# Weight bias and zero rows filled by DMA instead of memsets, and a reordered tail for the last two batches

A Trainium2 kernel in raw Bass, reviewed for correctness before it was run.

## The reference

~~~python
import numpy as np
import jax
import jax.numpy as jnp
def _softmax(x, axis=-1):
    return jax.nn.softmax(x, axis=axis)
def _gelu(x):
    return jax.nn.gelu(x, approximate=True)
def _silu(x):
    return jax.nn.silu(x)
def _sigmoid(x):
    return jax.nn.sigmoid(x)
def _layernorm(x, axis=-1, eps=1e-05):
    m = jnp.mean(x, axis=axis, keepdims=True)
    v = jnp.var(x, axis=axis, keepdims=True)
    return (x - m) / jnp.sqrt(v + eps)
def _scatter_add(tgt, idx, src, axis=0):
    return tgt.at[idx].add(src)
def _segment_sum(src, seg, n):
    return jax.ops.segment_sum(src, seg, n)
kernel_name = 'mk_sandwich_d1_jaxref_r8_de2e92'
def setup_inputs(seed: int=0):
    np.random.seed(seed)
    _w = jnp.asarray
    def _L0_attn_setup():
        import jax, jax.numpy as jnp
        import numpy as np
        DIM = 128
        HEADS = 16
        DIM_HEAD = 64
        SCALE = DIM_HEAD ** (-0.5)
        def _split_heads(t):
            b, n, _ = t.shape
            return t.reshape(b, n, HEADS, DIM_HEAD).transpose(0, 2, 1, 3)
        key = jax.random.key(seed)
        ks = jax.random.split(key, 7)
        init = lambda k, shape: jax.random.normal(k, shape, dtype=jnp.float32) * shape[0] ** (-0.5)
        return {'x': jax.random.normal(ks[0], (4, 512, DIM), dtype=jnp.float32), 'Wq': init(ks[1], (DIM, HEADS * DIM_HEAD)), 'Wk': init(ks[2], (DIM, HEADS * DIM_HEAD)), 'Wv': init(ks[3], (DIM, HEADS * DIM_HEAD)), 'Wg': init(ks[4], (DIM, HEADS * DIM_HEAD)), 'bg': jnp.zeros((HEADS * DIM_HEAD,), dtype=jnp.float32), 'Wo': init(ks[5], (HEADS * DIM_HEAD, DIM))}
    _L0_attn_in = _L0_attn_setup()
    def _L0_ffn_setup():
        import jax, jax.numpy as jnp
        import numpy as np
        DIM = 128
        def _reference_tuple_inner(x, W_r, W_k, W_v, mu_r, mu_k):
            B, T, C = x.shape
            x_prev = jnp.concatenate([jnp.zeros((B, 1, C), x.dtype), x[:, :-1, :]], axis=1)
            xr = mu_r * x + (1.0 - mu_r) * x_prev
            xk = mu_k * x + (1.0 - mu_k) * x_prev
            r = jax.nn.sigmoid(jnp.einsum('btc,dc->btd', xr, W_r))
            k = jnp.einsum('btc,dc->btd', xk, W_k)
            k_act = jnp.square(jax.nn.relu(k))
            out = r * jnp.einsum('btc,dc->btd', k_act, W_v)
            new_state = x[:, -1, :]
            return (out, new_state)
        key = jax.random.key(seed)
        ks = jax.random.split(key, 6)
        B, T, C = (8, 256, DIM)
        x = jax.random.normal(ks[0], (B, T, C), dtype=jnp.float32)
        s = 1.0 / np.sqrt(C)
        W_r = jax.random.uniform(ks[1], (C, C), jnp.float32, -s, s)
        W_k = jax.random.uniform(ks[2], (C, C), jnp.float32, -s, s)
        W_v = jax.random.uniform(ks[3], (C, C), jnp.float32, -s, s)
        mu_r = jax.random.uniform(ks[4], (C,), jnp.float32)
        mu_k = jax.random.uniform(ks[5], (C,), jnp.float32)
        return {'x': x, 'W_r': W_r, 'W_k': W_k, 'W_v': W_v, 'mu_r': mu_r, 'mu_k': mu_k}
    _L0_ffn_in = _L0_ffn_setup()
    _d = {'L0_attn_x': _L0_attn_in['x'], 'L0_attn_Wq': _L0_attn_in['Wq'], 'L0_attn_Wk': _L0_attn_in['Wk'], 'L0_attn_Wv': _L0_attn_in['Wv'], 'L0_attn_Wg': _L0_attn_in['Wg'], 'L0_attn_bg': _L0_attn_in['bg'], 'L0_attn_Wo': _L0_attn_in['Wo'], 'L0_ffn_W_r': _L0_ffn_in['W_r'], 'L0_ffn_W_k': _L0_ffn_in['W_k'], 'L0_ffn_W_v': _L0_ffn_in['W_v'], 'L0_ffn_mu_r': _L0_ffn_in['mu_r'], 'L0_ffn_mu_k': _L0_ffn_in['mu_k']}
    _x0 = _d['L0_attn_x']
    _d['L0_attn_x'] = jax.random.normal(jax.random.fold_in(jax.random.key(seed), 1), (8, 512, 128), dtype=_x0.dtype)
    del _x0
    return _d
def reference(L0_attn_x, L0_attn_Wq, L0_attn_Wk, L0_attn_Wv, L0_attn_Wg, L0_attn_bg, L0_attn_Wo, L0_ffn_W_r, L0_ffn_W_k, L0_ffn_W_v, L0_ffn_mu_r, L0_ffn_mu_k):
    def _L0_attn_ref(x, Wq, Wk, Wv, Wg, bg, Wo):
        import jax, jax.numpy as jnp
        import numpy as np
        DIM = 128
        HEADS = 16
        DIM_HEAD = 64
        SCALE = DIM_HEAD ** (-0.5)
        def _split_heads(t):
            b, n, _ = t.shape
            return t.reshape(b, n, HEADS, DIM_HEAD).transpose(0, 2, 1, 3)
        q = _split_heads(x @ Wq)
        k = _split_heads(x @ Wk)
        v = _split_heads(x @ Wv)
        g = _split_heads(x @ Wg + bg)
        q = jax.nn.elu(q) + 1.0
        k = jax.nn.elu(k) + 1.0
        g = jax.nn.sigmoid(g)
        kv = jnp.einsum('bhnd,bhne->bhde', k, v)
        k_sum = k.sum(axis=-2)
        z = 1.0 / jnp.clip(jnp.einsum('bhnd,bhd->bhn', q, k_sum), 1e-06)
        out = jnp.einsum('bhnd,bhde->bhne', q * SCALE, kv)
        out = out * z[..., None] * g
        b, h, n, d = out.shape
        out = out.transpose(0, 2, 1, 3).reshape(b, n, h * d)
        return out @ Wo
    def _L0_ffn_ref(x, W_r, W_k, W_v, mu_r, mu_k):
        import jax, jax.numpy as jnp
        import numpy as np
        DIM = 128
        def _reference_tuple_inner(x, W_r, W_k, W_v, mu_r, mu_k):
            B, T, C = x.shape
            x_prev = jnp.concatenate([jnp.zeros((B, 1, C), x.dtype), x[:, :-1, :]], axis=1)
            xr = mu_r * x + (1.0 - mu_r) * x_prev
            xk = mu_k * x + (1.0 - mu_k) * x_prev
            r = jax.nn.sigmoid(jnp.einsum('btc,dc->btd', xr, W_r))
            k = jnp.einsum('btc,dc->btd', xk, W_k)
            k_act = jnp.square(jax.nn.relu(k))
            out = r * jnp.einsum('btc,dc->btd', k_act, W_v)
            new_state = x[:, -1, :]
            return (out, new_state)
        return _reference_tuple_inner(x, W_r, W_k, W_v, mu_r, mu_k)[0]
    x = L0_attn_x
    x = x + _layernorm(_L0_attn_ref(_layernorm(x, axis=-1), L0_attn_Wq, L0_attn_Wk, L0_attn_Wv, L0_attn_Wg, L0_attn_bg, L0_attn_Wo), axis=-1)
    x = x + _layernorm(_L0_ffn_ref(_layernorm(x, axis=-1), L0_ffn_W_r, L0_ffn_W_k, L0_ffn_W_v, L0_ffn_mu_r, L0_ffn_mu_k), axis=-1)
    return x
_drawn_inputs = setup_inputs
def setup_inputs(seed=0):
    import zlib
    import numpy as np
    out = dict(_drawn_inputs(seed))
    spreads = {'L0_attn_bg': (0.0, 0.329)}
    factors = {}
    for name, (base, spread) in spreads.items():
        noise = np.random.default_rng([zlib.crc32(name.encode()), seed]).standard_normal(out[name].shape)
        drawn = base * np.exp(spread * noise) if base else spread * noise
        out[name] = jnp.asarray(drawn.astype(out[name].dtype))
    for name, factor in factors.items():
        out[name] = (out[name] * factor).astype(out[name].dtype)
    return out
~~~

## The kernel before

This version passed the check below.

Parts that the change does not touch are left out, as marked.

~~~python
from contextlib import ExitStack
import numpy as np
import concourse.bass as bass
from concourse import mybir
F32 = mybir.dt.float32
F32R = mybir.dt.float32r
ACT = mybir.ActivationFunctionType
ALU = mybir.AluOpType
P = 128
B, T, C = 8, 512, 128
H, D = 16, 64
HD = H * D
NT = T // P
NC = HD // P
NK = NT * HD // T
HALF = 512
QUAD = 96
PAIRS = NC // 2
DW = 32
KVW = D + 2
YB = 4
RING = 4
A_LAG = 3
WO_LAG = 2
EPS = 1e-5
KV_SCALE = 0.5 * D ** -0.5
def constants():
    p = np.arange(P)
    ident = np.eye(P)
    sel = np.zeros((P, NC, P))
    denmask = np.zeros((P, NC, DW))
    for c in range(NC):
        for head in range(2):
            for copy in range(2):
                col = 2 * (c // 4) + head + 4 * copy
                sel[DW * (c % 4) + col, c, D * head:D * head + D] = 1.0
                denmask[D * head:D * head + D, c, col] = 1.0
    ones_row = np.where(p == C - 1, 1.0, 0.0)[:, None].repeat(2 * H, 1)
    parts = [ident, sel.reshape(P, -1), denmask.reshape(P, -1), ones_row]
    return np.ascontiguousarray(np.concatenate(parts, 1).astype(np.float32))
def sandwich(nc, x, Wq, Wk, Wv, Wg, bg, Wo, W_r, W_k, W_v, mu_r, mu_k, consts, out):
    with ExitStack() as ctx:
        def sb(name, shape, dt=F32):
            return ctx.enter_context(nc.sbuf_tensor(name, shape, dt))
        def sem(name):
            return ctx.enter_context(nc.semaphore(name))
        bank = [ctx.enter_context(nc.psum_tensor(f"bank{i}", [P, HALF], F32)) for i in range(8)]
        ybank = bank[0:YB]
        abank = bank[4:6]
        def kbanks(b):
            return bank[0:4] if isinstance(b, int) and b == 0 else bank[0:2]
        def spare(b, c):
            return c == 0 or isinstance(b, int) and b == B - 1 and c % 2 == 0
        def zbank(b, c):
            return abank[0] if spare(b, c) else bank[2]
        def numbank(b, c):
            return abank[1] if spare(b, c) else bank[3]
        dbank = bank[6]
        sbank = bank[7]
# ... lines 60 to 71 left out
        x_in = sb("x_in", [P, NT, C])
        x_res = sb("x_res", [P, NT, C])
        stats0, mv0 = sb("stats0", [P, NT, 6]), sb("mv0", [P, NT, 6])
        rstd0 = sb("rstd0", [P, NT])
# ... lines 76 to 79 left out
        k = q = sb("kq", [P, NC, T])
        th = o = sb("gate_out", [P, NC, T])
        k_hi, k_lo = sb("k_hi", [P, RING, HALF], F32R), sb("k_lo", [P, RING, HALF], F32R)
        o_hi, o_lo = sb("o_hi", [P, RING, T], F32R), sb("o_lo", [P, RING, T], F32R)
        ktx = sb("ktx", [P, HD])
        kv = sb("kv", [P, NC, P])
        ksum_w = sb("ksum_w", [P, NC, DW])
        den, z = sb("den", [P, T]), sb("z", [P, T], F32R)
        zt_f, zt_hi = sb("zt_f", [P, NT, 4, 4]), sb("zt_hi", [P, NT, 4, 4], F32R)
        zt = sb("zt", [P, NT, 4, DW])
        gz = sb("gz", [P, 2, T])
        tail = sb("tail", [P, 8, T])
        def rows(n):
            return tail[:, n, :].rearrange("p (t c) -> p t c", c=C)
        attn_t, dx, xr, xk, r_t = (tail[:, n, :] for n in range(5))
        n1, x1, x2n = (rows(n) for n in range(5, 8))
        w_f = {n: tail[:, 2 * i:2 * i + 2, :].rearrange("p s n -> p (s n)") for i, n in enumerate("kqgv")}
        w_last = {n: th[:, 2 * i:2 * i + 2, :].rearrange("p s n -> p (s n)") for i, n in enumerate("kqgv")}
        wo_f = gz[:, :, :].rearrange("p s n -> p (s n)")
        stats1, mv1, rstd1 = sb("stats1", [P, NT, 6]), sb("mv1", [P, NT, 6]), sb("rstd1", [P, NT])
        stats2, mv2, rstd2 = sb("stats2", [P, NT, 6]), sb("mv2", [P, NT, 6]), sb("rstd2", [P, NT])
        stats3, mv3, rstd3 = sb("stats3", [P, NT, 6]), sb("mv3", [P, NT, 6]), sb("rstd3", [P, NT])
        nmr2, nmr3 = sb("nmr2", [P, NT]), sb("nmr3", [P, NT])
        x2t = sb("x2t", [P, T + 1])
        k_relu, k_act, mix_t = sb("k_relu", [P, T]), sb("k_act", [P, T]), sb("mix_t", [P, T])
        n3, y_out = sb("n3", [P, NT, C]), sb("y_out", [P, NT, C])
        power = sb("power", [P, NT])
        minus1 = sb("minus1", [P, 1])
        ld_w = {n: sem(f"ld_w{n}") for n in "kqgvo"}
        ld_ident, ld_cst, ld_mix, ld_x, ld_res, st_out = (sem(n) for n in ("ld_ident", "ld_cst", "ld_mix", "ld_x", "ld_res", "st_out"))
        fills, row_fills, w_cent, w_hi_ready, w_lo_ready = sem("fills"), sem("row_fills"), sem("w_cent"), sem("w_hi_ready"), sem("w_lo_ready")
        wk_hi_ready, wk_lo_ready = sem("wk_hi_ready"), sem("wk_lo_ready")
        sel_ready, wv_ready, wm_tr, wm_ready = sem("sel_ready"), sem("wv_ready"), sem("wm_tr"), sem("wm_ready")
        st0, var0, rs0, xn_ready = sem("st0"), sem("var0"), sem("rs0"), sem("xn_ready")
        xnhi_ready, xnlo_ready, xt_tr = sem("xnhi_ready"), sem("xnlo_ready"), sem("xt_tr")
        xthi_ready, xtlo_ready = sem("xthi_ready"), sem("xtlo_ready")
        yk_ready, yq_ready, yg_ready, zb_ready = sem("yk_ready"), sem("yq_ready"), sem("yg_ready"), sem("zb_ready")
        ek_ready, eq_ready, th_ready = sem("ek_ready"), sem("eq_ready"), sem("th_ready")
        k_ready, khi_ready, klo_ready, k_used = sem("k_ready"), sem("khi_ready"), sem("klo_ready"), sem("k_used")
        q_ready, ktx_ready, ktv_ready, kv_ready = sem("q_ready"), sem("ktx_ready"), sem("ktv_ready"), sem("kv_ready")
        ksum_ready, den_ready, den_out, den_tr = sem("ksum_ready"), sem("den_ready"), sem("den_out"), sem("den_tr")
        zt_step, zt_ready, z_tr = sem("zt_step"), sem("zt_ready"), sem("z_tr")
        z_ready, num_ready, gz_ready, o_ready = sem("z_ready"), sem("num_ready"), sem("gz_ready"), sem("o_ready")
        ohi_ready, olo_ready, o_used, at_ready = sem("ohi_ready"), sem("olo_ready"), sem("o_used"), sem("at_ready")
        attn_tr, st1, var1, rs1, n1_ready = sem("attn_tr"), sem("st1"), sem("var1"), sem("rs1"), sem("n1_ready")
        x1_ready, st2, var2, rs2, x2n_ready = sem("x1_ready"), sem("st2"), sem("var2"), sem("rs2"), sem("x2n_ready")
        x2_tr, x2t_ready, dx_ready = sem("x2_tr"), sem("x2t_ready"), sem("dx_ready")
        xr_ready, xk_ready, mr_ready, mk_ready = sem("xr_ready"), sem("xk_ready"), sem("mr_ready"), sem("mk_ready")
        rt_ready, relu_ready, kact_ready, mv_ready = sem("rt_ready"), sem("relu_ready"), sem("kact_ready"), sem("mv_ready")
        last = {n: sem(f"last_{n}") for n in (
            "attn", "attn_tr", "stats", "var", "rstd", "n1", "x1", "x2n", "x2_tr", "x2t", "dx", "xr", "xk",
            "mr", "mk", "r", "relu", "kact", "mv", "mix", "mix_tr", "offsets", "n3", "y")}
        mix_ready, mix_tr, st3, var3 = sem("mix_ready"), sem("mix_tr"), sem("st3"), sem("var3")
        nmr2_ready = sem("nmr2_ready")
        rs3, nmr3_ready, n3_ready, y_ready = sem("rs3"), sem("nmr3_ready"), sem("n3_ready"), sem("y_ready")
        def need(eng, s, b, per, n):
            if isinstance(b, int) and b * per + n <= 0:
                return
            eng.wait_ge(s, b * per + n)
        def tiles(h):
            return slice(NT // 2 * h, NT // 2 * (h + 1))
        def tokens(h):
            return slice(T // 2 * h, T // 2 * (h + 1))
        x_v = x.rearrange("b (t p) c -> b p t c", p=P)
        out_v = out.rearrange("b (t p) c -> b p t c", p=P)
        block = ctx.enter_context(nc.Block())
        @block.sync
        def _(sp):
            def load_centred(n, w, filled):
                top, low = slice(0, QUAD), slice(QUAD, C - 1)
                last_row = w[C - 1:C, :]
                sp.dma_start(w_f[n][top, :], w[top, :]).then_inc(ld_w[n], 16)
                sp.dma_start(w_last[n][top, :], last_row.to_broadcast([QUAD, HD])).then_inc(ld_w[n], 16)
                sp.wait_ge(row_fills, filled)
                sp.dma_start(w_f[n][low, :], w[low, :]).then_inc(ld_w[n], 16)
                sp.dma_start(w_last[n][low, :], last_row.to_broadcast([C - 1 - QUAD, HD])).then_inc(ld_w[n], 16)
            sp.dma_start(x_in[:, :, :], x_v[0]).then_inc(ld_x, 16)
            load_centred("k", Wk, 1)
            load_centred("q", Wq, 2)
            load_centred("g", Wg, 3)
            sp.dma_start(w_f["g"][C - 1:C, :], bg.rearrange("(a n) -> a n", a=1)).then_inc(ld_w["g"], 16)
            load_centred("v", Wv, 4)
            sp.dma_start(wo_f.rearrange("p (j n) -> p j n", j=NC),
                         Wo.rearrange("(j p) n -> p j n", p=P)).then_inc(ld_w["o"], 16)
            for n, w in enumerate((W_r, W_k, W_v)):
                sp.dma_start(wm_raw[:, n, :], w).then_inc(ld_mix, 16)
            for n, m in enumerate((mu_r, mu_k)):
                sp.dma_start(mu[:, n:n + 1], m.rearrange("(c a) -> c a", a=1)).then_inc(ld_mix, 16)
            def body(b, one, two, ahead):
                if ahead:
                    need(sp, xn_ready, b, NT, NT)
                    sp.dma_start(x_in[:, :, :], x_v[b + 1]).then_inc(ld_x, 16)
                if one:
                    need(sp, x1_ready, b, 1, -1)
                    sp.dma_start(x_res[:, :, :], x_v[b - 1]).then_inc(ld_res, 16)
                if two:
                    need(sp, y_ready, b, 1, -1)
                    sp.dma_start(out_v[b - 2], y_out[:, :, :]).then_inc(st_out, 16)
            body(0, False, False, True)
            body(1, True, False, True)
            with sp.Fori(2, B - 1) as b:
                body(b, True, True, True)
            body(B - 1, True, True, False)
            body(B, True, True, False)
            for h in range(2):
                sp.wait_ge(last["y"], h + 1)
                sp.dma_start(out_v[B - 1][:, tiles(h), :], y_out[:, tiles(h), :]).then_inc(st_out, 16)
            sp.wait_ge(st_out, 16 * (B + 1))
        @block.tensor
        def _(pe):
# ... lines 190 to 197 left out
            def transpose_x(b):
                need(pe, xn_ready, b, NT, NT)
                if isinstance(b, int) and b == 0:
                    pe.wait_ge(ld_ident, 16)
                transposes(lambda t: xn[:, t, :]).then_inc(xt_tr, 1)
            def project_k(b, i):
                t, half = i // 2, i % 2
# ... lines 205 to 284 left out
            def numerator(b, c):
# ... lines 286 to 291 left out
                pe.matmul(numbank(b, c)[:, :], kv[:, c, :], q[:, c, :], start=True, stop=True).then_inc(num_ready, 1)
            def project_out(b, c):
                if c == 0:
                    need(pe, z_ready, b, 1, 1)
# ... lines 296 to 311 left out
            def tail_attn(b):
                need(pe, at_ready, b, 1, 1)
                need(pe, n3_ready, b, NT, 0)
                transposes(lambda t: attn_t[:, P * t:P * t + P]).then_inc(attn_tr, 1)
            def tail_x2(b, after):
                need(pe, x2n_ready, b, NT, NT)
                need(pe, xthi_ready, after, 1, 1)
                need(pe, xtlo_ready, after, 1, 1)
                transposes(lambda t: x2n[:, t, :]).then_inc(x2_tr, 1)
            def tail_r(b):
                need(pe, xr_ready, b, 1, 1)
# ... lines 323 to 330 left out
            def tail_mix(b):
                need(pe, mix_ready, b, 1, 1)
                transposes(lambda t: mix_t[:, P * t:P * t + P]).then_inc(mix_tr, 1)
            def outputs_and_k(b, main, one, two):
                for i in range(NK):
                    for c in ((0, 1), ())[i] if i < 2 else (i,):
                        if one:
                            broadcast_z(b - 1, c)
                            numerator(b - 1, c)
                    if main:
                        project_k(b, i)
                    if main and i >= A_LAG:
                        add_ktx(b, i - A_LAG)
                    if one and i >= WO_LAG:
                        project_out(b - 1, i - WO_LAG)
                    if two and i == 1:
                        tail_x2(b - 2, b - 1 if not main else b)
                    if two and i == 4:
                        tail_r(b - 2)
                    if two and i == 5:
                        tail_k(b - 2)
                    if two and i == 6:
                        tail_v(b - 2)
                    if two and i == 7:
                        tail_mix(b - 2)
            def q_and_gate(b, one, ahead):
                first = isinstance(b, int) and b == 0
                if first:
                    pe.wait_ge(w_hi_ready, 1)
                    pe.wait_ge(w_lo_ready, 1)
                for c in range(NC):
                    project_q(b, c)
                    if c < A_LAG:
                        add_ktx(b, NK - A_LAG + c)
                    if one and c < WO_LAG:
                        project_out(b - 1, NC - WO_LAG + c)
                    if c == 4:
                        if first:
# ... lines 369 to 374 left out
                if first:
                    pe.wait_ge(w_hi_ready, 2)
                    pe.wait_ge(w_lo_ready, 2)
                project_g(b, 0)
                denominators(b, 0)
                project_g(b, 1)
                denominators(b, 1)
                for c in range(2, NC):
# ... lines 383 to 387 left out
                    if first and c == 2:
                        pe.wait_ge(ld_mix, 80)
                        for n in range(3):
                            mm = pe.transpose(sbank[:, C * n:C * n + C], wm_raw[:, n, :], ident)
                        mm.then_inc(wm_tr, 1)
                if first:
                    pe.wait_ge(wm_ready, 2)
                    pe.wait_ge(sel_ready, 1)
                    pe.wait_ge(w_hi_ready, 3)
                    pe.wait_ge(w_lo_ready, 3)
                if ahead:
                    if one:
                        need(pe, n1_ready, b, NT, 0)
                    transpose_x(b + 1)
            transpose_x(0)
            outputs_and_k(0, True, False, False)
            q_and_gate(0, False, True)
            outputs_and_k(1, True, True, False)
            q_and_gate(1, True, True)
            with pe.Fori(2, B - 1) as b:
                outputs_and_k(b, True, True, True)
                q_and_gate(b, True, True)
            outputs_and_k(B - 1, True, True, True)
            q_and_gate(B - 1, True, False)
            outputs_and_k(B, False, True, True)
            for c in range(NC - WO_LAG, NC):
                project_out(B - 1, c)
            def transposes_half(dst, src, h, s):
                for t in range(NT)[tiles(h)]:
                    mm = pe.transpose(dst[:, P * t:P * t + P], src(t), ident)
                mm.then_inc(s, 1)
            def product_half(dst, n, src, h, s):
                pe.matmul(dst[:, tokens(h)], wm_t[:, n, :], src[:, tokens(h)], start=True, stop=True).then_inc(s, 1)
            for h in range(2):
                pe.wait_ge(last["attn"], h + 1)
                transposes_half(bank[0 + h], lambda t: attn_t[:, P * t:P * t + P], h, last["attn_tr"])
            for h in range(2):
                pe.wait_ge(last["x2n"], h + 1)
                transposes_half(bank[2 + h], lambda t: x2n[:, t, :], h, last["x2_tr"])
            for h in range(2):
                pe.wait_ge(last["xk"], h + 1)
                product_half(bank[4 + h], 1, xk, h, last["mk"])
                if h == 1:
                    pe.wait_ge(n3_ready, (B - 1) * NT)
                pe.wait_ge(last["xr"], h + 1)
                product_half(bank[6 + h], 0, xr, h, last["mr"])
# ... lines 434 to 440 left out
        def _(act):
# ... lines 442 to 449 left out
            def exp_k(b, i):
# ... lines 451 to 455 left out
                act.activation(e[:, i % RING, :], kbanks(b)[i % len(kbanks(b))][:, :], ACT.Exp,
                               bias=minus1[:, 0:1]).then_inc(ek_ready, 1)
            def round_k(b, i):
                need(act, k_ready, b, NK, i + 1)
                need(act, k_used, b, NK, i + 1 - RING)
                act.activation(k_hi[:, i % RING, :], k[:, i, :], ACT.Copy).then_inc(khi_ready, 1)
            def exp_q(b, c):
# ... lines 463 to 467 left out
                act.activation(e[:, c % RING, :], ybank[c % YB][:, :], ACT.Exp,
                               bias=minus1[:, 0:1]).then_inc(eq_ready, 1)
            def tanh_g(b, c):
                need(act, yg_ready, b, NC, c + 1)
                need(act, olo_ready, b, NC, c + 1 - NC)
                act.activation(th[:, c, :], ybank[c % YB][:, :], ACT.Tanh, scale=0.5).then_inc(th_ready, 1)
            def take_kv(b, half):
                need(act, ksum_ready, b, 2, half + 1)
# ... lines 476 to 507 left out
            def norm_x1(b):
                need(act, nmr2_ready, b, 1, 1)
                need(act, x2_tr, b, 1, 0)
                for t in range(NT):
                    act.activation(x2n[:, t, :], x1[:, t, :], ACT.Identity,
                                   bias=nmr2[:, t:t + 1], scale=rstd2[:, t:t + 1]).then_inc(x2n_ready, 1)
            def norm3(b):
                need(act, nmr3_ready, b, 1, 1)
                need(act, y_ready, b, 1, 0)
                for t in range(NT):
                    act.activation(n3[:, t, :], sbank[:, P * t:P * t + P], ACT.Identity,
                                   bias=nmr3[:, t:t + 1], scale=rstd3[:, t:t + 1]).then_inc(n3_ready, 1)
            def round_w(n, src):
                act.activation(w_hi[n][:, :], src, ACT.Copy).then_inc(w_hi_ready, 1)
            def outputs_and_k(b, main, one, two):
                first = isinstance(b, int) and b == 0
                for i in range(NK):
# ... lines 525 to 543 left out
                    if first and i == 2:
                        act.wait_ge(w_cent, 3)
                        round_w("q", w_f["q"])
                    if first and i == 4:
                        act.wait_ge(w_cent, 4)
                        round_w("g", w_f["g"])
                    if first and i == 6:
                        act.wait_ge(ld_w["o"], 16)
                        round_w("o", wo_f)
                    if main:
                        round_k(b, i)
            def q_and_gate(b, one, two, ahead):
# ... lines 556 to 575 left out
                if ahead:
                    split_xt(b + 1)
                    split_x(b + 1)
            act.dma_start(ident, consts[:, 0:P]).then_inc(ld_ident, 16)
            act.dma_start(cst[:, P:], consts[:, P:]).then_inc(ld_cst, 16)
            act.wait_ge(fills, 1)
            act.activation(nmr3[:, 0:1], minus1[:, 0:1], ACT.Exp)
            for half in range(2):
                cols = slice(HALF * half, HALF * half + HALF)
                act.wait_ge(w_cent, half + 1)
                act.activation(w_hi["k"][:, cols], w_f["k"][:, cols], ACT.Copy).then_inc(wk_hi_ready, 1)
                if half == 0:
                    split_xt(0)
# ... lines 589 to 610 left out
            for h in range(2):
# ... lines 612 to 614 left out
                act.activation(r_t[:, tokens(h)], bank[6 + h][:, tokens(h)], ACT.Tanh, scale=0.5).then_inc(last["r"], 1)
            act.wait_ge(y_ready, B - 1)
            for h in range(2):
                act.wait_ge(last["offsets"], h + 1)
                for t in range(NT)[tiles(h)]:
                    act.activation(n3[:, t, :], bank[2 + h][:, P * t:P * t + P], ACT.Identity,
                                   bias=nmr3[:, t:t + 1], scale=rstd3[:, t:t + 1]).then_inc(last["n3"], 1)
        @block.vector
        def _(dve):
            def moments(src, stats, mv, s_st, s_var, b, n=slice(0, NT)):
                count = n.stop - n.start
                steps = count + 5
                for t in range(n.start, n.stop):
                    dve.bn_stats(stats[:, t, :], src(t)).then_inc(s_st, 1)
                need(dve, s_st, b, steps, count)
                dve.tensor_tensor(mv[:, n, 2], stats[:, n, 1], stats[:, n, 4], ALU.subtract).then_inc(s_st, 1)
                dve.tensor_tensor(mv[:, n, 3], stats[:, n, 1], stats[:, n, 4], ALU.add).then_inc(s_st, 1)
                dve.scalar_tensor_tensor(mv[:, n, 4], stats[:, n, 2], C * EPS, stats[:, n, 5],
                                         ALU.add, ALU.add).then_inc(s_st, 1)
# ... lines 634 to 636 left out
                need(dve, s_st, b, steps, count + 2)
                dve.tensor_scalar(mv[:, n, 0], mv[:, n, 3], 0.5, None, ALU.mult).then_inc(s_st, 1)
                need(dve, s_st, b, steps, count + 4)
                dve.scalar_tensor_tensor(mv[:, n, 1], mv[:, n, 4], 1.0 / C, mv[:, n, 5],
# ... lines 641 to 679 left out
            def take_den(b):
                need(dve, den_ready, b, 1, 1)
                need(dve, den_tr, b, 1, 0)
                dve.tensor_scalar(den[:, :], dbank[:, :], 1e-6, None, ALU.max).then_inc(den_out, 1)
            def reciprocals(b):
                need(dve, den_tr, b, 1, 1)
# ... lines 686 to 747 left out
            def rest_w(n, src, count):
                dve.wait_ge(w_hi_ready, count)
                dve.tensor_tensor(w_lo[n][:, :], src, w_hi[n][:, :].bitcast(F32), ALU.subtract).then_inc(w_lo_ready, 1)
            def outputs_and_k(b, main, one, two, ahead):
                first = isinstance(b, int) and b == 0
                for i in range(NK):
# ... lines 754 to 778 left out
                    if first and i == 1:
                        dve.wait_ge(ld_w["q"], 64)
                        centre(w_f["q"], w_f["q"], w_last["q"], w_cent)
                    if first and i == 2:
                        rest_w("q", w_f["q"], 1)
                    if first and i == 3:
                        dve.wait_ge(ld_w["g"], 80)
                        centre(w_f["g"], w_f["g"], w_last["g"], w_cent)
                    if first and i == 4:
                        rest_w("g", w_f["g"], 2)
                    if first and i == 5:
                        dve.wait_ge(ld_cst, 16)
                        dve.tensor_copy(wv_aug[:, :, D:KVW],
                                        ones_row.rearrange("p (h w) -> p h w", w=2)).then_inc(wv_ready, 1)
                        dve.wait_ge(ld_w["v"], 64)
                        centre(wv_aug[:, :, 0:D], w_f["v"].rearrange("p (h d) -> p h d", d=D),
                               w_last["v"].rearrange("p (h d) -> p h d", d=D), wv_ready)
# ... lines 796 to 823 left out
                if first:
                    dve.tensor_copy(sel[:, :, :], sel_f.rearrange("p (c n) -> p c n", n=P)).then_inc(sel_ready, 1)
                if one:
                    moments_x1(b - 1)
            dve.memset(minus1[:, :], -1.0)
            dve.memset(power[:, :], -0.5)
            dve.memset(x2t[:, 0:1], 0.0)
            dve.memset(xn[:, :, C - 1:C], 1.0).then_inc(fills, 1)
            dve.memset(kv[:, :, :], 0.0)
            dve.memset(zt[:, :, :, :], 0.0)
            moments_x(0)
            norm_x(0)
            dve.wait_ge(ld_w["k"], 64)
            for half in range(2):
                cols = slice(HALF * half, HALF * half + HALF)
                centre(w_f["k"][:, cols], w_f["k"][:, cols], w_last["k"][:, cols], w_cent)
            for half in range(2):
                cols = slice(HALF * half, HALF * half + HALF)
                dve.wait_ge(wk_hi_ready, half + 1)
                dve.tensor_tensor(w_lo["k"][:, cols], w_f["k"][:, cols], w_hi["k"][:, cols].bitcast(F32),
                                  ALU.subtract).then_inc(wk_lo_ready, 1)
            outputs_and_k(0, True, False, False, True)
            q_and_gate(0, False, False, True)
            outputs_and_k(1, True, True, False, True)
            q_and_gate(1, True, False, True)
            with dve.Fori(2, B - 1) as b:
                outputs_and_k(b, True, True, True, True)
                q_and_gate(b, True, True, True)
            outputs_and_k(B - 1, True, True, True, False)
            q_and_gate(B - 1, True, True, False)
            outputs_and_k(B, False, True, True, False)
            moments_mix(B - 2)
            offsets_mix(B - 2)
            for h in range(2):
                dve.wait_ge(last["attn_tr"], h + 1)
                moments(lambda t: bank[0 + h][:, P * t:P * t + P], stats1, mv1, last["stats"], last["var"], h, tiles(h))
            dve.wait_ge(x1_ready, B - 1)
            dve.wait_ge(y_ready, B - 1)
            dve.wait_ge(ld_res, 16 * B)
            for h in range(2):
                dve.wait_ge(last["rstd"], 1 + h)
                for t in range(NT)[tiles(h)]:
                    step = dve.tensor_scalar(n1[:, t, :], bank[0 + h][:, P * t:P * t + P], mv1[:, t, 0:1],
                                             rstd1[:, t:t + 1], ALU.subtract, ALU.mult)
                step.then_inc(last["n1"], 1)
                dve.wait_ge(last["n1"], h + 1)
                dve.tensor_tensor(x1[:, tiles(h), :], n1[:, tiles(h), :], x_res[:, tiles(h), :],
                                  ALU.add).then_inc(last["x1"], 1)
            for h in range(2):
                dve.wait_ge(last["x1"], h + 1)
                moments(lambda t: x1[:, t, :], stats2, mv2, last["stats"], last["var"], 2 + h, tiles(h))
            dve.wait_ge(x2_tr, B - 1)
            for h in range(2):
                dve.wait_ge(last["rstd"], 3 + h)
                for t in range(NT)[tiles(h)]:
                    step = dve.tensor_scalar(x2n[:, t, :], x1[:, t, :], mv2[:, t, 0:1], rstd2[:, t:t + 1],
                                             ALU.subtract, ALU.mult)
                step.then_inc(last["x2n"], 1)
            dve.wait_ge(mk_ready, B - 1)
            for h in range(2):
                prev = x2t[:, tokens(h)]
                dve.wait_ge(last["x2t"], h + 1)
                dve.tensor_tensor(dx[:, tokens(h)], x2t[:, T // 2 * h + 1:T // 2 * (h + 1) + 1], prev,
                                  ALU.subtract).then_inc(last["dx"], 1)
                dve.wait_ge(last["dx"], h + 1)
                dve.scalar_tensor_tensor(xk[:, tokens(h)], dx[:, tokens(h)], mu[:, 1:2], prev,
                                         ALU.mult, ALU.add).then_inc(last["xk"], 1)
                dve.scalar_tensor_tensor(xr[:, tokens(h)], dx[:, tokens(h)], mu[:, 0:1], prev,
# ... lines 892 to 902 left out
                                         ALU.add, ALU.mult).then_inc(last["mix"], 1)
            for h in range(2):
                dve.wait_ge(last["mix_tr"], h + 1)
                moments(lambda t: bank[2 + h][:, P * t:P * t + P], stats3, mv3, last["stats"], last["var"], 4 + h, tiles(h))
            dve.wait_ge(n3_ready, (B - 1) * NT)
            for h in range(2):
                dve.wait_ge(last["rstd"], 5 + h)
                dve.scalar_tensor_tensor(nmr3[:, tiles(h)], mv3[:, tiles(h), 0], -1.0, rstd3[:, tiles(h)],
                                         ALU.mult, ALU.mult).then_inc(last["offsets"], 1)
            dve.wait_ge(st_out, 16 * (B - 1))
            for h in range(2):
                dve.wait_ge(last["n3"], 2 * h + 2)
                dve.tensor_tensor(y_out[:, tiles(h), :], n3[:, tiles(h), :], x1[:, tiles(h), :],
                                  ALU.add).then_inc(last["y"], 1)
        @block.gpsimd
        def _(pool):
            def rsqrt(b, var_ready, mv, rstd, s, free=None):
                need(pool, var_ready, b, 1, 1)
                pool.tensor_tensor(rstd[:, :], mv[:, :, 1], power[:, :], ALU.pow).then_inc(s, 1)
            def split_x(b):
                need(pool, xnhi_ready, b, 1, 1)
                need(pool, k_used, b, NK, 0)
                pool.tensor_tensor(xn_lo[:, :, :], xn[:, :, :], xn_hi[:, :, :].bitcast(F32), ALU.subtract).then_inc(xnlo_ready, 1)
            def rest_k(b, i):
                need(pool, khi_ready, b, NK, i + 1)
# ... lines 928 to 935 left out
            def residual1(b):
                need(pool, n1_ready, b, NT, NT)
                need(pool, ld_res, b, 16, 16)
                need(pool, y_ready, b, 1, 0)
                pool.tensor_tensor(x1[:, :, :], n1[:, :, :], x_res[:, :, :], ALU.add).then_inc(x1_ready, 1)
            def difference(b):
                need(pool, x2t_ready, b, 1, 1)
                need(pool, xk_ready, b, 1, 0)
                pool.tensor_tensor(dx, x2t[:, 1:T + 1], x2t[:, 0:T], ALU.subtract).then_inc(dx_ready, 1)
            def residual2(b):
                need(pool, n3_ready, b, NT, NT)
                need(pool, st_out, b, 16, 0)
                pool.tensor_tensor(y_out[:, :, :], n3[:, :, :], x1[:, :, :], ALU.add).then_inc(y_ready, 1)
            def outputs_and_k(b, main, one, two, ahead):
                for i in range(NK):
                    if main and i == 0:
                        split_x(b)
                    if two and i == 2:
                        difference(b - 2)
                    if one:
                        rest_o(b - 1, i)
                    if main:
                        rest_k(b, i)
            def q_and_gate(b, one, two, ahead):
                if ahead:
                    rsqrt(b + 1, var0, mv0, rstd0, rs0)
                if two:
                    rsqrt(b - 2, var3, mv3, rstd3, rs3)
                if two:
                    residual2(b - 2)
                if one:
                    rsqrt(b - 1, var1, mv1, rstd1, rs1)
                    residual1(b - 1)
                    rsqrt(b - 1, var2, mv2, rstd2, rs2)
            def fill_rows(n, bias):
                if bias is not None:
                    pool.memset(w_f[n][QUAD:P, :], bias)
                pool.memset(w_last[n][QUAD:P, :], 0.0).then_inc(row_fills, 1)
            fill_rows("k", 1.0)
            fill_rows("q", 1.0)
            pool.wait_ge(fills, 1)
            pool.wait_ge(row_fills, 2)
            rsqrt(0, var0, mv0, rstd0, rs0)
            pool.wait_ge(rs0, 1)
            fill_rows("g", None)
            fill_rows("v", 0.0)
            pool.wait_ge(row_fills, 4)
            outputs_and_k(0, True, False, False, True)
            q_and_gate(0, False, False, True)
            outputs_and_k(1, True, True, False, True)
            q_and_gate(1, True, False, True)
            with pool.Fori(2, B - 1) as b:
                outputs_and_k(b, True, True, True, True)
                q_and_gate(b, True, True, True)
            outputs_and_k(B - 1, True, True, True, False)
            q_and_gate(B - 1, True, True, False)
            outputs_and_k(B, False, True, True, False)
            rsqrt(B - 2, var3, mv3, rstd3, rs3)
            residual2(B - 2)
            pool.wait_ge(n1_ready, (B - 1) * NT)
            pool.wait_ge(x2n_ready, (B - 1) * NT)
            pool.wait_ge(n3_ready, (B - 1) * NT)
            for i, (mv, rstd) in enumerate(((mv1, rstd1), (mv2, rstd2), (mv3, rstd3))):
                for h in range(2):
                    pool.wait_ge(last["var"], 2 * i + h + 1)
                    pool.tensor_tensor(rstd[:, tiles(h)], mv[:, tiles(h), 1], power[:, tiles(h)],
                                       ALU.pow).then_inc(last["rstd"], 1)
_INS = ['L0_attn_x', 'L0_attn_Wq', 'L0_attn_Wk', 'L0_attn_Wv', 'L0_attn_Wg', 'L0_attn_bg', 'L0_attn_Wo',
        'L0_ffn_W_r', 'L0_ffn_W_k', 'L0_ffn_W_v', 'L0_ffn_mu_r', 'L0_ffn_mu_k']
def kernel(**inputs):
    import concourse.bacc as _bacc
    from concourse.bass_utils import run_bass_kernel_spmd as _run
    nc = _bacc.Bacc("TRN2", target_bir_lowering=False, num_devices=1)
    arrays = {f"in_{n}_dram": np.ascontiguousarray(inputs[n]) for n in _INS}
    arrays["in_consts_dram"] = constants()
    args = [nc.dram_tensor(n, a.shape, mybir.dt.from_np(a.dtype), kind="ExternalInput").ap()
            for n, a in arrays.items()]
    args.append(nc.dram_tensor("out_0_dram", (B, T, C), F32, kind="ExternalOutput").ap())
    sandwich(nc, *args)
    r = _run(nc, [arrays], core_ids=[0])
    return r.results[0]["out_0_dram"]
~~~

## The change

The start-up no longer waits for Pool memsets before the lower weight rows can load: row 127 of the staged weights and of the broadcast last rows comes from a small constant DRAM tensor in two DMAs. To make that row one contiguous run, the staging slots of `v` and `g` are exchanged. At the end, the last batch keeps its first residual in the idle `x_in` buffer, so it need not wait for the previous batch's final residual on Pool, which moves behind the first pair of rsqrt steps. One output projection of the last batch is also issued earlier on the tensor engine.

~~~diff
--- before.py
+++ after.py
@@ -13,9 +13,8 @@
 NT = T // P
 NC = HD // P
 NK = NT * HD // T
 HALF = 512
-QUAD = 96
 PAIRS = NC // 2
 DW = 32
 KVW = D + 2
 YB = 4
@@ -37,9 +36,11 @@
                 denmask[D * head:D * head + D, c, col] = 1.0
     ones_row = np.where(p == C - 1, 1.0, 0.0)[:, None].repeat(2 * H, 1)
     parts = [ident, sel.reshape(P, -1), denmask.reshape(P, -1), ones_row]
     return np.ascontiguousarray(np.concatenate(parts, 1).astype(np.float32))
-def sandwich(nc, x, Wq, Wk, Wv, Wg, bg, Wo, W_r, W_k, W_v, mu_r, mu_k, consts, out):
+def row_fill():
+    return np.concatenate([np.ones((1, 2 * HD)), np.zeros((1, 5 * HD))], 1).astype(np.float32)
+def sandwich(nc, x, Wq, Wk, Wv, Wg, bg, Wo, W_r, W_k, W_v, mu_r, mu_k, consts, fill, out):
     with ExitStack() as ctx:
         def sb(name, shape, dt=F32):
             return ctx.enter_context(nc.sbuf_tensor(name, shape, dt))
         def sem(name):
@@ -92,11 +93,12 @@
         def rows(n):
             return tail[:, n, :].rearrange("p (t c) -> p t c", c=C)
         attn_t, dx, xr, xk, r_t = (tail[:, n, :] for n in range(5))
         n1, x1, x2n = (rows(n) for n in range(5, 8))
-        w_f = {n: tail[:, 2 * i:2 * i + 2, :].rearrange("p s n -> p (s n)") for i, n in enumerate("kqgv")}
-        w_last = {n: th[:, 2 * i:2 * i + 2, :].rearrange("p s n -> p (s n)") for i, n in enumerate("kqgv")}
+        w_f = {n: tail[:, 2 * i:2 * i + 2, :].rearrange("p s n -> p (s n)") for i, n in enumerate("kqvg")}
+        w_last = {n: th[:, 2 * i:2 * i + 2, :].rearrange("p s n -> p (s n)") for i, n in enumerate("kqvg")}
         wo_f = gz[:, :, :].rearrange("p s n -> p (s n)")
+        last_x1 = x_in
         stats1, mv1, rstd1 = sb("stats1", [P, NT, 6]), sb("mv1", [P, NT, 6]), sb("rstd1", [P, NT])
         stats2, mv2, rstd2 = sb("stats2", [P, NT, 6]), sb("mv2", [P, NT, 6]), sb("rstd2", [P, NT])
         stats3, mv3, rstd3 = sb("stats3", [P, NT, 6]), sb("mv3", [P, NT, 6]), sb("rstd3", [P, NT])
         nmr2, nmr3 = sb("nmr2", [P, NT]), sb("nmr3", [P, NT])
@@ -105,10 +107,10 @@
         n3, y_out = sb("n3", [P, NT, C]), sb("y_out", [P, NT, C])
         power = sb("power", [P, NT])
         minus1 = sb("minus1", [P, 1])
         ld_w = {n: sem(f"ld_w{n}") for n in "kqgvo"}
-        ld_ident, ld_cst, ld_mix, ld_x, ld_res, st_out = (sem(n) for n in ("ld_ident", "ld_cst", "ld_mix", "ld_x", "ld_res", "st_out"))
-        fills, row_fills, w_cent, w_hi_ready, w_lo_ready = sem("fills"), sem("row_fills"), sem("w_cent"), sem("w_hi_ready"), sem("w_lo_ready")
+        ld_fill, ld_ident, ld_cst, ld_mix, ld_x, ld_res, st_out = (sem(n) for n in ("ld_fill", "ld_ident", "ld_cst", "ld_mix", "ld_x", "ld_res", "st_out"))
+        fills, w_cent, w_hi_ready, w_lo_ready = sem("fills"), sem("w_cent"), sem("w_hi_ready"), sem("w_lo_ready")
         wk_hi_ready, wk_lo_ready = sem("wk_hi_ready"), sem("wk_lo_ready")
         sel_ready, wv_ready, wm_tr, wm_ready = sem("sel_ready"), sem("wv_ready"), sem("wm_tr"), sem("wm_ready")
         st0, var0, rs0, xn_ready = sem("st0"), sem("var0"), sem("rs0"), sem("xn_ready")
         xnhi_ready, xnlo_ready, xt_tr = sem("xnhi_ready"), sem("xnlo_ready"), sem("xt_tr")
@@ -144,22 +146,23 @@
         out_v = out.rearrange("b (t p) c -> b p t c", p=P)
         block = ctx.enter_context(nc.Block())
         @block.sync
         def _(sp):
-            def load_centred(n, w, filled):
-                top, low = slice(0, QUAD), slice(QUAD, C - 1)
-                last_row = w[C - 1:C, :]
-                sp.dma_start(w_f[n][top, :], w[top, :]).then_inc(ld_w[n], 16)
-                sp.dma_start(w_last[n][top, :], last_row.to_broadcast([QUAD, HD])).then_inc(ld_w[n], 16)
-                sp.wait_ge(row_fills, filled)
-                sp.dma_start(w_f[n][low, :], w[low, :]).then_inc(ld_w[n], 16)
-                sp.dma_start(w_last[n][low, :], last_row.to_broadcast([C - 1 - QUAD, HD])).then_inc(ld_w[n], 16)
+            def load_centred(n, w):
+                for rows in (slice(0, 112), slice(112, C - 1)):
+                    last_row = w[C - 1:C, :].to_broadcast([rows.stop - rows.start, HD])
+                    sp.dma_start(w_f[n][rows, :], w[rows, :]).then_inc(ld_w[n], 16)
+                    sp.dma_start(w_last[n][rows, :], last_row).then_inc(ld_w[n], 16)
             sp.dma_start(x_in[:, :, :], x_v[0]).then_inc(ld_x, 16)
-            load_centred("k", Wk, 1)
-            load_centred("q", Wq, 2)
-            load_centred("g", Wg, 3)
+            sp.dma_start(tail[C - 1:C, 0:6, :].rearrange("p s n -> p (s n)"),
+                         fill[0:1, 0:3 * HD]).then_inc(ld_fill, 16)
+            sp.dma_start(th[C - 1:C, :, :].rearrange("p s n -> p (s n)"),
+                         fill[0:1, 3 * HD:]).then_inc(ld_fill, 16)
+            load_centred("k", Wk)
+            load_centred("q", Wq)
+            load_centred("g", Wg)
             sp.dma_start(w_f["g"][C - 1:C, :], bg.rearrange("(a n) -> a n", a=1)).then_inc(ld_w["g"], 16)
-            load_centred("v", Wv, 4)
+            load_centred("v", Wv)
             sp.dma_start(wo_f.rearrange("p (j n) -> p j n", j=NC),
                          Wo.rearrange("(j p) n -> p j n", p=P)).then_inc(ld_w["o"], 16)
             for n, w in enumerate((W_r, W_k, W_v)):
                 sp.dma_start(wm_raw[:, n, :], w).then_inc(ld_mix, 16)
@@ -350,8 +353,10 @@
                     if two and i == 5:
                         tail_k(b - 2)
                     if two and i == 6:
                         tail_v(b - 2)
+                    if not main and i == 7:
+                        project_out(b - 1, NC - WO_LAG)
                     if two and i == 7:
                         tail_mix(b - 2)
             def q_and_gate(b, one, ahead):
                 first = isinstance(b, int) and b == 0
@@ -409,9 +414,9 @@
                 q_and_gate(b, True, True)
             outputs_and_k(B - 1, True, True, True)
             q_and_gate(B - 1, True, False)
             outputs_and_k(B, False, True, True)
-            for c in range(NC - WO_LAG, NC):
+            for c in range(NC - WO_LAG + 1, NC):
                 project_out(B - 1, c)
             def transposes_half(dst, src, h, s):
                 for t in range(NT)[tiles(h)]:
                     mm = pe.transpose(dst[:, P * t:P * t + P], src(t), ident)
@@ -832,8 +837,9 @@
             dve.memset(kv[:, :, :], 0.0)
             dve.memset(zt[:, :, :, :], 0.0)
             moments_x(0)
             norm_x(0)
+            dve.wait_ge(ld_fill, 32)
             dve.wait_ge(ld_w["k"], 64)
             for half in range(2):
                 cols = slice(HALF * half, HALF * half + HALF)
                 centre(w_f["k"][:, cols], w_f["k"][:, cols], w_last["k"][:, cols], w_cent)
@@ -857,27 +863,26 @@
             for h in range(2):
                 dve.wait_ge(last["attn_tr"], h + 1)
                 moments(lambda t: bank[0 + h][:, P * t:P * t + P], stats1, mv1, last["stats"], last["var"], h, tiles(h))
             dve.wait_ge(x1_ready, B - 1)
-            dve.wait_ge(y_ready, B - 1)
             dve.wait_ge(ld_res, 16 * B)
             for h in range(2):
                 dve.wait_ge(last["rstd"], 1 + h)
                 for t in range(NT)[tiles(h)]:
                     step = dve.tensor_scalar(n1[:, t, :], bank[0 + h][:, P * t:P * t + P], mv1[:, t, 0:1],
                                              rstd1[:, t:t + 1], ALU.subtract, ALU.mult)
                 step.then_inc(last["n1"], 1)
                 dve.wait_ge(last["n1"], h + 1)
-                dve.tensor_tensor(x1[:, tiles(h), :], n1[:, tiles(h), :], x_res[:, tiles(h), :],
+                dve.tensor_tensor(last_x1[:, tiles(h), :], n1[:, tiles(h), :], x_res[:, tiles(h), :],
                                   ALU.add).then_inc(last["x1"], 1)
             for h in range(2):
                 dve.wait_ge(last["x1"], h + 1)
-                moments(lambda t: x1[:, t, :], stats2, mv2, last["stats"], last["var"], 2 + h, tiles(h))
+                moments(lambda t: last_x1[:, t, :], stats2, mv2, last["stats"], last["var"], 2 + h, tiles(h))
             dve.wait_ge(x2_tr, B - 1)
             for h in range(2):
                 dve.wait_ge(last["rstd"], 3 + h)
                 for t in range(NT)[tiles(h)]:
-                    step = dve.tensor_scalar(x2n[:, t, :], x1[:, t, :], mv2[:, t, 0:1], rstd2[:, t:t + 1],
+                    step = dve.tensor_scalar(x2n[:, t, :], last_x1[:, t, :], mv2[:, t, 0:1], rstd2[:, t:t + 1],
                                              ALU.subtract, ALU.mult)
                 step.then_inc(last["x2n"], 1)
             dve.wait_ge(mk_ready, B - 1)
             for h in range(2):
@@ -911,9 +916,9 @@
                                          ALU.mult, ALU.mult).then_inc(last["offsets"], 1)
             dve.wait_ge(st_out, 16 * (B - 1))
             for h in range(2):
                 dve.wait_ge(last["n3"], 2 * h + 2)
-                dve.tensor_tensor(y_out[:, tiles(h), :], n3[:, tiles(h), :], x1[:, tiles(h), :],
+                dve.tensor_tensor(y_out[:, tiles(h), :], n3[:, tiles(h), :], last_x1[:, tiles(h), :],
                                   ALU.add).then_inc(last["y"], 1)
         @block.gpsimd
         def _(pool):
             def rsqrt(b, var_ready, mv, rstd, s, free=None):
@@ -966,21 +971,10 @@
                 if one:
                     rsqrt(b - 1, var1, mv1, rstd1, rs1)
                     residual1(b - 1)
                     rsqrt(b - 1, var2, mv2, rstd2, rs2)
-            def fill_rows(n, bias):
-                if bias is not None:
-                    pool.memset(w_f[n][QUAD:P, :], bias)
-                pool.memset(w_last[n][QUAD:P, :], 0.0).then_inc(row_fills, 1)
-            fill_rows("k", 1.0)
-            fill_rows("q", 1.0)
             pool.wait_ge(fills, 1)
-            pool.wait_ge(row_fills, 2)
             rsqrt(0, var0, mv0, rstd0, rs0)
-            pool.wait_ge(rs0, 1)
-            fill_rows("g", None)
-            fill_rows("v", 0.0)
-            pool.wait_ge(row_fills, 4)
             outputs_and_k(0, True, False, False, True)
             q_and_gate(0, False, False, True)
             outputs_and_k(1, True, True, False, True)
             q_and_gate(1, True, False, True)
@@ -990,25 +984,26 @@
             outputs_and_k(B - 1, True, True, True, False)
             q_and_gate(B - 1, True, True, False)
             outputs_and_k(B, False, True, True, False)
             rsqrt(B - 2, var3, mv3, rstd3, rs3)
-            residual2(B - 2)
             pool.wait_ge(n1_ready, (B - 1) * NT)
             pool.wait_ge(x2n_ready, (B - 1) * NT)
-            pool.wait_ge(n3_ready, (B - 1) * NT)
             for i, (mv, rstd) in enumerate(((mv1, rstd1), (mv2, rstd2), (mv3, rstd3))):
                 for h in range(2):
                     pool.wait_ge(last["var"], 2 * i + h + 1)
                     pool.tensor_tensor(rstd[:, tiles(h)], mv[:, tiles(h), 1], power[:, tiles(h)],
                                        ALU.pow).then_inc(last["rstd"], 1)
+                if i == 0:
+                    residual2(B - 2)
 _INS = ['L0_attn_x', 'L0_attn_Wq', 'L0_attn_Wk', 'L0_attn_Wv', 'L0_attn_Wg', 'L0_attn_bg', 'L0_attn_Wo',
         'L0_ffn_W_r', 'L0_ffn_W_k', 'L0_ffn_W_v', 'L0_ffn_mu_r', 'L0_ffn_mu_k']
 def kernel(**inputs):
     import concourse.bacc as _bacc
     from concourse.bass_utils import run_bass_kernel_spmd as _run
     nc = _bacc.Bacc("TRN2", target_bir_lowering=False, num_devices=1)
     arrays = {f"in_{n}_dram": np.ascontiguousarray(inputs[n]) for n in _INS}
     arrays["in_consts_dram"] = constants()
+    arrays["in_fill_dram"] = row_fill()
     args = [nc.dram_tensor(n, a.shape, mybir.dt.from_np(a.dtype), kind="ExternalInput").ap()
             for n, a in arrays.items()]
     args.append(nc.dram_tensor("out_0_dram", (B, T, C), F32, kind="ExternalOutput").ap())
     sandwich(nc, *args)
~~~

## The check

The check is the build for the chip, then a run in the instruction-level simulator with its race detector on. The run must end, and the outputs must be finite and agree with the reference within bounds. The ways it can end:

A. it passes
B. a data race: two accesses to the same memory (SBUF, PSUM or DRAM) that nothing orders, a PSUM bank conflict among them
C. a semaphore race: a wait that different increments can meet, or an increment or clear that is not ordered with a wait and can change what the wait sees
D. deadlock or hang: instructions wait on each other for ever, whether the build finds the cycle, the simulator stops, or the run times out
E. NaN or inf turns up in an output or on the way
F. wrong values: finite, but they differ from the reference by more than the check allows
G. a read of memory that was never written or still holds another tile's data, or an access out of bounds
H. the build refuses the kernel: no space, an operand or instruction that the hardware rules do not allow, or a check of the builder such as low-precision accumulation
I. the chip stops the program with an error

## The review, before the run

**Fill rows.** `row_fill()` gives 2·HD ones and 5·HD zeros, 7168 values.
- `tail[C - 1:C, 0:6, :]` is 6·512 = 3072 = 3·HD. With the order "kqvg", rows k and q get 1.0 and row v gets 0.0.
- `th[C - 1:C, :, :]` is 8·512 = 4096 = 4·HD zeros, taken from `fill[0:1, 3 * HD:]`, which has exactly 4·HD left.
- Row 127 of `w_f["g"]` (slots 6 and 7) is outside the fill and still comes from `bg`.
- Rows 0–111 and 112–126 come from `load_centred`, so all 128 rows are written once and no two DMAs overlap.

**Load counts.** `ld_w[n]` for k, q and v gets four DMAs, 64, and `g` gets 80 with the bias. The waits are 64, 64, 80 and 64. `ld_fill` gets two DMAs, and `dve.wait_ge(ld_fill, 32)` precedes the first `centre`. All later `centre` calls are on the same engine, and other engines read through `w_cent`, `wk_lo_ready`, `w_hi_ready`, `w_lo_ready` or `wv_ready`. Every wait is for a full total, so no partial DMA count can satisfy it.

**Exchanged slots.** `w_f["v"]` now lies under `r_t` and `n1`, and `w_f["g"]` under `x1` and `x2n`. Those are first written for batch 0, in trip 1 (`n1`, `x1`) or trip 2 (`r_t`, `x2n`). That follows the attention output, which follows PE's waits `w_hi_ready`/`w_lo_ready` 2 and 3 and its use of `wv_aug`. `w_last["v"]` now lies under `th[:, 4:6]`. `tanh_g(0, 4)` needs `project_g(0, 4)`, after the whole q loop and the kv product, hence after `centre` of v.

**`last_x1 = x_in`.** The last load into `x_in` is `x_v[7]`, issued in `body(6)`. Its readers are `moments_x(7)` and `norm_x(7)` on the vector engine, long before the tail writes it. No `x_in` load follows, since `body(B - 1)` and `body(B)` have `ahead` False. The shape is that of `x1`, and all four visible tail uses were renamed.

**Removed `dve.wait_ge(y_ready, B - 1)`.**
- `x1` of batch B-2, which `residual2(B - 2)` reads, is no longer overwritten.
- `n1` is still guarded by `x1_ready`.
- `n3` is guarded by ACT's `act.wait_ge(y_ready, B - 1)`.
- `y_out` is guarded by `st_out` ≥ 16·(B-1), and SP issues that store only after `y_ready` ≥ B-1.
- `mv2` is rewritten only after `last["rstd"]` 1, which Pool posts after its batch B-2 rsqrt of `mv2` and after its `x2n_ready` wait.

**Removed Pool wait on `n3_ready`.** It guarded `rstd3`. The write of `rstd3` is at i = 2, and `residual2(B - 2)` at i = 0 already waits `n3_ready` ≥ (B-2)·NT + NT.

**Deadlock.** Pool now needs `last["var"]` 2 before `residual2(B - 2)`. The first two variances need only the attention transposes and vector moments, neither waiting on `y_ready`. SP's `body(B)` issues the `x_res` load before it blocks on `y_ready`, so `ld_res` 16·B is reachable. `norm3(B - 2)` depends on `offsets_mix(B - 2)`, placed before the tail. It cannot depend on the tail's rstd values, because the old order required it before them.

**Moved projection.** `project_out(B - 1, 6)` runs at i = 7, after projection 5 and numerators 6 and 7. The remainder is `range(7, 8)`, so each c runs once and in order. It now precedes `tail_mix(B - 2)`, so output tile 6 must not depend on `mix_tr`. The consumers of `mix_tr` (`moments_mix`, then `norm3`) follow `outputs_and_k(B, ...)`, and Pool's `rest_o` is inside the loop.

**Other.** The argument order `consts, fill, out` matches the dictionary order. The local `rows` in `load_centred` shadows a helper harmlessly. The semaphore count is unchanged. `QUAD` and `row_fills` have no remaining visible use.

Least trusted: the early `project_out` ahead of `tail_mix`, since ACT's rounding of tile 6 sits in omitted lines; next, the dropped `y_ready` wait.

Chances: A 89%, B 4%, C 1%, D 3%, E 0.5%, F 1%, G 0.5%, H 1%, I 0%.

Forecast: A.

## The result

The version passed the check.

## Which parts matter

Each of these was run through the same check:

- the change without its part at lines 354 to 836 (from `if two and i == 7:`) of the kernel before: failed with a semaphore race ("SemaphoreRace: The program ends on core 0 but no engine of the core is ordered after these semaphore increments. Wait for each on core 0 before the program ends (a plain Pool drain also waits for Pool's own DMAs): /   semaphore $105 ld_fill: SP (I-53) (incremented it to 16), SP (I-54) (incremented it to 32)")

## Why

The change holds because each wait it removes goes with the memsets it ordered or is replaced by a different buffer or by another wait, and the one new semaphore is waited for in full.

**Fill rows.** The two fill DMAs add 16 each to `ld_fill`, and `dve.wait_ge(ld_fill, 32)` stands before the first `centre`. The lengths are 6·512 = 3072 = 3·HD and 8·512 = 4096 = 4·HD, together the 7·HD values of `row_fill()`. The k and q rows get 1.0, and the v row gets 0.0.

`ld_w["k"]` ≥ 64 counts only the four k loads. The fill needs its own wait, since its increments must be waited for before the program ends.

The run with one part left out bears on this. Without that wait the check reported that no engine is "ordered after these semaphore increments" and named `ld_fill`. That part also held the edits around the moved projection, but the message names `ld_fill` alone.

**Slot order.** The order "kqvg" makes slots 0 to 5 hold k, q and v. Under the old "kqgv" the fill would have covered row 127 of g, which the `bg` DMA also writes, and left row 127 of v unwritten (not run).

**First residual of the last batch.** The vector engine no longer waits for `y_ready` before this write. It is safe because the destination is now `last_x1 = x_in`, so `residual2(B - 2)` can still read `x1`. The last load into `x_in` is `x_v[7]`, issued by SP's `body(6)`, and that batch's moments and normalisation precede the tail. Keeping `x1` as destination while dropping the wait would have let the vector engine write under Pool's read (not run).

**Other buffers behind the dropped waits.**
- `n3` keeps `act.wait_ge(y_ready, B - 1)`.
- `y_out` keeps `dve.wait_ge(st_out, 16 * (B - 1))`, which is 112, or seven stores.
- `rstd3` is written at i = 2, after `residual2(B - 2)` at i = 0. That call waits for `n3_ready` ≥ 6·4 + 4 = 28, the same 28 as the removed line.

**Order of waits.** In Pool's code the waits for `last["var"]` 1 and 2 stand before `residual2(B - 2)`. In the vector engine's code the moments that post those two stand before the wait on `st_out`. SP's `body(B)` starts the `x_res` load before its wait on `y_ready`. So in the printed code nothing upstream of the seventh `y_ready` waits for it.

**Moved projection.** At i = 7 the loop issues projection 5, then projection 6, and the remainder `range(NC - WO_LAG + 1, NC)` is only 7. Leaving the old range would have issued projection 6 twice (not run).

**Not settled.** No run isolates the exchanged slots, the moved projection, `last_x1` or the moved `residual2`. No gain in time is shown. For code in the left-out lines only the pass speaks.

## On a chip

The pass covers ordering and values as the simulator models them; no chip run is shown, nor any time saved. "ScalarE: Activation LUTs" in the Trainium skill says Exp is evaluated from piecewise cubics, with errors measured at up to 165 ULP for inputs in [1,2).

## The review in hindsight

The forecast of A was right. The deciding step was to ask, for each wait removed from the tail, which buffers it had protected: "`x1` of batch B-2, which `residual2(B - 2)` reads, is no longer overwritten", then `n1`, `n3`, `y_out`, `mv2` and `rstd3`, each with its remaining guard. The sums for the fill rows, 3·HD and 4·HD, and the full totals of `ld_w` and `ld_fill` closed the start-up.

The argument about `norm3(B - 2)` was also sound. The old Pool code waited for `n3_ready` before the tail's rstd values, so `norm3` could not depend on them.

One small gap remains. The review treated `dve.wait_ge(ld_fill, 32)` only as data ordering. The run without it was stopped by another rule: when the program ends, some engine must be ordered after a DMA's semaphore increments, as by a wait (a plain Pool drain also serves for Pool's own DMAs). This line is the only visible wait on `ld_fill`, so it does both jobs. The review's count of `ld_fill` against that wait was enough to find it, though the review did not name this rule.

## What to carry to other kernels

When a change adds a DMA with its own semaphore, find the wait for its full total. The run with the wait left out was refused because no engine was ordered after the increments when the program ended. A wait on another DMA from the same issuing engine need not stand in for it when the program ends: here the waits on `ld_w` did not. When a change drops a wait, list every buffer the wait protected and name the line that protects each one now.
